# A change to a kernel

A Trainium2 kernel in raw Bass. Each change is traced through the code before it is run; then its result is given, and at the end why.

## The inputs

From the reference program:

~~~python
kernel_name = 'mk_gnn_resnorm_d4_gnn_r64_f66bf6'
~~~

The reference program's inputs, by name, type and shape:

~~~text
x: float32 [100000, 64]
src: int32 [25000]
dst: int32 [25000]
edge_attr_3: float32 [25000, 3]
L0_gnn_Wd1: float32 [3, 64]
L0_gnn_bd1: float32 [64]
L0_gnn_g1: float32 [64]
L0_gnn_b1: float32 [64]
L0_gnn_Wd2: float32 [64, 64]
L0_gnn_bd2: float32 [64]
L0_gnn_g2: float32 [64]
L0_gnn_b2: float32 [64]
L0_gnn_W1: float32 [64, 64]
L0_gnn_W2: float32 [64, 64]
L0_gnn_W3: float32 [64, 64]
L1_gnn_W_l: float32 [64, 64]
L1_gnn_W_r: float32 [64, 64]
L1_gnn_b: float32 [64]
L1_gnn_gamma: float32 [64]
L1_gnn_beta: float32 [64]
L2_gnn_W: float32 [1, 128]
L2_gnn_b: float32 [1]
L3_gnn_W1: float32 [128, 64]
L3_gnn_b1: float32 [128]
L3_gnn_W2: float32 [128, 128]
L3_gnn_b2: float32 [128]
L3_gnn_W3: float32 [64, 128]
L3_gnn_b3: float32 [64]
~~~

## The kernel

This version passes the check below. Parts that the changes do not touch are left out, as marked.

~~~python
import math
import concourse.bass as bass
from concourse import mybir
from contextlib import ExitStack
F32 = mybir.dt.float32
I32 = mybir.dt.int32
BF16 = mybir.dt.bfloat16
ALU = mybir.AluOpType
ACT = mybir.ActivationFunctionType
AX = mybir.AxisListType.X
N = 100000
E = 25000
C = 64
H = 128
P = 128
CT = 4
CE = CT * P
ITERS = -(-E // (2 * CE))
EP = ITERS * 2 * CE
NT = EP // P
ST = 10
NODE_ROWS = 8
DN = P * NODE_ROWS
D_FULL = N // DN
# ... lines 25 to 29 left out
GELU = "gelu_and_others"
LN_EXP = "natural_log_exp_and_others"
# ... lines 32 to 34 left out
    def sb(self, name, shape, dt=F32):
        return self.ctx.enter_context(self.nc.sbuf_tensor(name, shape, dt))
    def dram(self, name, shape, dt=F32):
        return self.nc.dram_tensor(name, shape, dt, kind="Internal").ap()
class Stage:
# ... lines 40 to 45 left out
    def sb(self, name, shape, dt=F32):
        return self.ctx.enter_context(self.nc.sbuf_tensor(f"{self.name}_{name}", shape, dt))
    def ps(self, name, shape, dt=F32):
        return self.ctx.enter_context(self.nc.psum_tensor(f"{self.name}_{name}", shape, dt))
    def sem(self, name):
        s = self.nc.alloc_semaphore(f"{self.name}_{name}")
        self.sems.append(s)
        return s
    def pair(self, name):
        return [self.sem(f"{name}0"), self.sem(f"{name}1")]
# ... lines 56 to 61 left out
def groups(ap, n):
    return ap.rearrange("p (n f) -> p n f", n=n)
def over(ap, f):
    return ap.unsqueeze(2).to_broadcast([ap.shape[0], ap.shape[1], f])
def row(ap, n):
    return ap.rearrange("(a n) -> a n", a=1)
def build(nc, a, out):
    ctx = ExitStack()
    with ctx:
        k = Plan(nc, ctx)
        k.ident = k.sb("ident", [P, P])
        k.ones = k.sb("ones", [P, H])
        k.same = k.sb("same", [P, EP], BF16)
# ... lines 75 to 82 left out
        k.rcount = k.sb("rcount", [P, NT])
        k.ones3 = k.sb("ones3", [3, P], BF16)
        k.parts = k.sb("parts", [9, 2 * H + C], BF16)
        k.eps = k.sb("eps", [P, 4])
        k.minus = k.sb("minus", [P, P])
        k.center = k.sb("center", [P, P])
# ... lines 89 to 95 stand in the diff
        k.wcat = k.sb("wcat", [P, C])
        k.wbn = k.sb("wbn", [P, C])
        k.wbn_r = k.sb("wbn_r", [P, P])
        k.bnrow = k.sb("bnrow", [1, 3, C])
        k.shift = k.sb("shift", [1, NODE_ROWS, C])
        k.w_att_s = k.sb("w_att_s", [P, C])
# ... lines 102 to 112 left out
        k.mlp = k.dram("mlp", (C, EP))
        k.x1 = k.dram("x1", (N, C))
# ... lines 115 to 137 left out
def index_stage(nc, k, a):
    Q = NT // 2
    with Stage(nc, "ix") as g:
# ... lines 141 to 151 left out
        dsteps = g.sem("dsteps"); dturned = g.sem("dturned"); dlogs = g.sem("dlogs"); roots_out = g.sem("roots_out")
        cuts = g.sem("cuts")
# ... lines 154 to 156 left out
        loaded = g.sem("loaded"); ends_in = g.sem("ends_in"); none_in = g.sem("none_in")
        consts = g.sem("consts"); wsteps = g.sem("wsteps"); esteps = g.sem("esteps"); turned = g.sem("turned")
        tables = g.sem("tables"); win_in = g.pair("win_in"); win_used = g.pair("win_used")
        filled = g.sem("filled"); zeros = g.sem("zeros"); made = g.sem("made")
        dstp = a["dstp"]
        with nc.Block() as block:
            n_loads = []
            @block.sync
            def _(sp):
                def load(dst, src):
                    sp.dma_start(dst, src).then_inc(loaded, 16)
                    n_loads.append(1)
# ... lines 169 to 171 left out
                for h in range(2):
                    rows = slice(C * h, C * h + C)
                    load(k.w_logit[0:C, rows], a["L0_gnn_W2"])
                    load(k.w_logit[C:P, rows], a["L0_gnn_W1"])
                    for n, name in enumerate(("g1", "b1", "g2", "b2")):
                        load(k.col[rows, n:n + 1], a["L0_gnn_" + name].rearrange("(n a) -> n a", a=1))
                    load(k.w1[rows, :], a["W1T"])
# ... lines 179 to 187 stand in the diff
                for n, name in enumerate(("b", "gamma", "beta")):
                    load(k.bnrow[:, n, :], row(a["L1_gnn_" + name], C))
                load(k.w_att_s[:, :], a["L2_gnn_W"][:, 0:C].to_broadcast([P, C]))
                load(k.w_att_d[:, :], a["L2_gnn_W"][:, C:P].to_broadcast([P, C]))
                load(k.b_att[:, :], row(a["L2_gnn_b"], 1).to_broadcast([P, 1]))
                load(k.col[:, 4:5], a["L3_gnn_b1"].rearrange("(n a) -> n a", a=1))
# ... lines 194 to 196 left out
                load(k.b1row[:, :], row(a["L3_gnn_b1"], H).to_broadcast([P, H]))
                for at, name, n in ((0, "b1", H), (H, "b2", H), (2 * H, "b3", C)):
                    load(bfull[:, at:at + n], row(a["L3_gnn_" + name], n).to_broadcast([9, n]))
                load(k.b3[:, :], row(a["L3_gnn_b3"], C).to_broadcast([P, C]))
                sp.wait_ge(none_in, 1)
                sp.dma_start(k.where.rearrange("(q n) a -> q (n a)", q=80), none[:, :]).then_inc(filled, 16)
                with sp.Fori(0, ITERS) as j:
                    for b in range(2):
                        sp.wait_ge(win_used[b], j)
                        sp.dma_start(win[b][:, :], row(dstp[bass.ds((2 * j + b) * CE, CE + 1)], CE + 1)
                                     .to_broadcast([P, CE + 1])).then_inc(win_in[b], 16)
                sp.wait_ge(dsteps, 8)
                for n in range(9):
                    sp.dma_start(row(k.roots[n, :], EP).rearrange("a (q e) -> (a q) e", e=2 * P), rcut[n // 3][:, :])\
# ... lines 211 to 215 left out
            def _(pool):
                gp = nc.gpsimd
                gp.memset(none[:, :], NONE).then_inc(none_in, 1)
                gp.memset(k.wd2[:, :], 0.0).then_inc(zeros, 1)
                gp.memset(k.ident[:, :], 0.0)
# ... lines 221 to 225 left out
                gp.memset(k.eps[:, 3:4], 1.0).then_inc(consts, 1)
# ... lines 227 to 230 left out
            def _(pe):
# ... lines 232 to 237 left out
                i.then_inc(turned, 1)
# ... lines 239 to 243 left out
                nc.tensor.matmul(pc[:, :], crow[:, 2, 0:Q], k.ones[0:1, 0:1], start=True, stop=True).then_inc(dturned, 1)
# ... lines 245 to 263 left out
            def _(dve):
# ... lines 265 to 276 left out
                dve.wait_ge(turned, 1)
# ... lines 278 to 347 left out
def reuse(eng, sem, value):
    if not (isinstance(value, int) and value == 0):
        eng.wait_ge(sem, value)
def last_of(j, b):
    return 2 * j + (b + 1)
def mlp_and_gram_stage(nc, k, a):
    with Stage(nc, "mg") as g:
# ... lines 355 to 361 stand in the diff
        zs = [g.sb(f"zs{b}", [P, CT]) for b in range(2)]
        q = g.sb("q", [P, NT])
        act = [g.sb(f"act{b}", [P, CE // 2]) for b in range(2)]
        pz = [g.ps(f"pz{b}", [P, CT * C]) for b in range(2)]
# ... lines 366 to 372 stand in the diff
                e[n, layer] = g.sem(f"{n}{layer}")
# ... lines 374 to 380 stand in the diff
        pG = g.ps("pG", [P, P + 1])
# ... lines 382 to 402 stand in the diff
                        at = bass.ds((2 * j + b) * ST, ST)
                        pool.wait_ge(put_done[b], 16 * ST * j)
                        gp.tensor_copy(stage_i[b][:, :], k.put[:, at])
                        gp.tensor_copy(stage_v[b][:, :], edge[:, at]).then_inc(staged, 1)
                        pool.wait_ge(staged, last_of(j, b))
                        pool.sem_inc(passed, 1)
                        for t in range(ST):
                            gp.indirect_dma_start(
# ... lines 411 to 415 left out
                with pool.Fori(0, NT // (2 * ST)) as j:
                    for b in range(2):
                        at = bass.ds((2 * j + b) * ST, ST)
                        gp.tensor_copy(stage_i[b][:, :], k.src[:, at]).then_inc(staged, 1)
# ... lines 420 to 422 left out
                        for t in range(ST):
                            gp.indirect_dma_start(
                                out=stage_v[b][:, t:t + 1], out_offset=None, in_=k.where,
                                in_offset=bass.IndirectOffsetOnAxis(ap=stage_i[b][:, t:t + 1], axis=0),
                                bounds_check=bound, oob_is_err=False).then_inc(got[b], 16)
                    for b in range(2):
                        pool.wait_ge(got[b], 16 * ST * j + 16 * ST)
                        gp.tensor_copy(k.pos[:, bass.ds((2 * j + b) * ST, ST)], stage_v[b][:, :])\
# ... lines 431 to 449 stand in the diff
                            sp.wait_ge(d["cen"], 2 * q - 2)
                        sp.dma_start(X[w][b][0:p, :], node_rows(a["x"], 2 * q + b, p)).then_inc(x_in[w][b], 16)
# ... lines 452 to 458 stand in the diff
                    load(2 * j + 2, 0)
                    store(2 * j, 0)
                    load(2 * j + 3, 1)
                    store(2 * j + 1, 1)
# ... lines 463 to 468 stand in the diff
                    sp.wait_ge(x1_out[1][b], seen(pairs - 2, 1))
# ... lines 470 to 483 stand in the diff
                        i = t.matmul(pz[b][:, n * P:n * P + P], act[b][:, n * P:n * P + P], k.wd2[:, :],
                                     start=False, stop=n == CT // 2 - 1, skip_group_check=True)
# ... lines 486 to 531 stand in the diff
                    act_.wait_ge(e["sumsq", layer], 2 * ITERS)
                    s.activation(q[:, :], q[:, :], ACT.Ln, scale=1.0 / C, bias=k.eps[:, 0:1]).then_inc(var_ln, 1)
                    act_.wait_ge(var_ln, layer)
                    s.activation(q[:, :], q[:, :], ACT.Exp, scale=-0.5).then_inc(dev, 1)
# ... lines 536 to 563 stand in the diff
                        reuse(act_, d["sumsq"], 2 * q)
                        s.activation(Q[b][0:p, :], Y[w][b][0:p, :], ACT.Square).then_inc(d["sq"], 1)
                    for b, p in enumerate(sizes(q)):
                        act_.wait_ge(d["sumsq"], last_of(q, b))
                        s.activation(st[b][0:p, 1, :], st[b][0:p, 1, :], ACT.Ln, scale=1.0 / C,
                                     bias=k.eps[0:p, 0:1]).then_inc(d["ln"], 1)
# ... lines 570 to 581 stand in the diff
                def center_edges(j, layer):
                    for b in range(2):
                        dve.wait_ge(e["prod", layer], last_of(j, b))
                        v.tensor_reduce(out=zs[b][:, :], in_=groups(pz[b][:, :], CT), op=ALU.add, axis=AX)\
                            .then_inc(e["sum", layer], 1)
                    for b in range(2):
                        dve.wait_ge(e["sum", layer], last_of(j, b))
                        v.scalar_tensor_tensor(groups(z[:, bass.ds((2 * j + b) * CT * C, CT * C)], CT),
                                               over(zs[b][:, :], C), -1.0 / C, groups(pz[b][:, :], CT),
                                               ALU.mult, ALU.add).then_inc(e["cen", layer], 1)
                def sum_edges(j, layer):
                    for b in range(2):
                        dve.wait_ge(e["sq", layer], last_of(j, b))
                        dve.sem_inc(passed_dve, 1)
                        v.tensor_reduce(out=q[:, bass.ds((2 * j + b) * CT, CT)], in_=groups(zq[b][:, :], CT),
# ... lines 597 to 617 stand in the diff
                        dve.wait_ge(x_in[w][b], seen(q, w))
                        v.tensor_reduce(out=st[b][0:p, 0, :], in_=groups(X[w][b][0:p, :], NODE_ROWS),
                                        op=ALU.add, axis=AX).then_inc(d["sum"], 1)
                    for b, p in first:
                        dve.wait_ge(d["sum"], last_of(q, b))
                        v.scalar_tensor_tensor(groups(Y[w][b][0:p, :], NODE_ROWS), over(st[b][0:p, 0, :], C),
                                               -1.0 / C, groups(X[w][b][0:p, :], NODE_ROWS), ALU.mult, ALU.add)\
                            .then_inc(d["cen"], 1)
                    for b, p in second:
                        dve.wait_ge(d["dev"], last_of(r, b))
# ... lines 628 to 646 stand in the diff
                dve.wait_ge(dev, 4)
                v.tensor_tensor(k.gram[0:C, 0:C], pG[0:C, 0:C], lower[:, 0:C], ALU.add)
                v.tensor_tensor(k.gram[0:C, P:P + 1], pG[0:C, P:P + 1], lower[:, C:C + 1], ALU.add)
def node_rows(ap, chunk, parts):
    v = ap[bass.ds(chunk * DN, parts * NODE_ROWS)]
    return v.rearrange("(p n) f -> p (n f)", n=NODE_ROWS)
def attention_stage(nc, k, a):
    with Stage(nc, "at") as g:
        pairs = lambda name, shape, dt=F32: [g.sb(f"{name}{b}", shape, dt) for b in range(2)]
        both = lambda name, shape, dt=F32: [pairs(f"{name}{w}", shape, dt) for w in range(2)]
# ... lines 657 to 664 left out
        S = pairs("S", [P, CE])
        Y = both("Y", [P, 2 * CT * C])
        N1 = pairs("N1", [P, 2 * CT * C])
        Q = pairs("Q", [P, 2 * CT * C])
        Z = pairs("Z", [P, CT * C])
# ... lines 670 to 672 left out
        st = pairs("st", [P, 3, 2 * CT])
# ... lines 674 to 678 left out
        pG = g.ps("pG", [P, P + 1])
        got = [g.pair(f"got{w}_") for w in range(2)]; mlp_in = [g.pair(f"mlp_in{w}_") for w in range(2)]
        s1_out = g.pair("s1_out"); d1_out = g.pair("d1_out")
        e = {n: g.sem(n) for n in ("staged", "passed", "zeros", "starts", "turned", "ends", "anew", "products", "logits", "values",
# ... lines 683 to 695 left out
        with nc.Block() as block:
            @block.gpsimd
            def _(pool):
                gp = nc.gpsimd
                for w in range(2):
                    for b in range(2):
                        gp.memset(W[w][b][:, :], 0.0).then_inc(e["zeros"], 1)
                bound = pool.to_reg(N - 1)
                pool.wait_ge(e["zeros"], 4)
                def gather(q, w):
                    for b in range(2):
                        at = bass.ds((2 * q + b) * CT, CT)
                        if not isinstance(q, int) or q >= 2:
                            pool.wait_ge(e["turned"], 2 * q - 2)
                            pool.wait_ge(e["cen"], 2 * q - 2)
                        gp.tensor_copy(idx[w][b][:, 0:CT], k.src[:, at])
                        gp.tensor_copy(idx[w][b][:, CT:2 * CT], k.dst[:, at]).then_inc(e["staged"], 1)
# ... lines 713 to 729 left out
            def _(sp):
                def load(q, w):
                    for b in range(2):
                        if not isinstance(q, int) or q >= 2:
                            sp.wait_ge(e["weighed"], 2 * q - 2)
                        for h in (low, high):
                            sp.dma_start(V[w][b][h, :], k.mlp[:, bass.ds((2 * q + b) * CE, CE)])\
                                .then_inc(mlp_in[w][b], 16)
                def step(q, r, w):
                    if q is not None:
                        if not isinstance(q, int):
                            load(q + 1, 1 - w)
                        for b in range(2):
                            sp.wait_ge(e["norm"], last_of(q, b))
                            sp.dma_start(one(by_chunk(k.s1), 2 * q + b), ends(N1[b])[:, :, 0, :]).then_inc(s1_out[b], 16)
                    if r is not None:
                        for b in range(2):
                            sp.wait_ge(e["znorm"], last_of(r, b))
                            sp.dma_start(one(by_chunk(k.d1), 2 * r + b), groups(Z[b][:, :], CT)).then_inc(d1_out[b], 16)
# ... lines 749 to 762 left out
            def _(pe):
                t = nc.tensor
                def step(q, r, w):
                    if q is not None:
                        for b in range(2):
# ... lines 768 to 772 left out
                            i.then_inc(e["turned"], 1)
# ... lines 774 to 778 left out
                    if r is not None:
# ... lines 780 to 784 left out
                        for b in range(2):
                            pe.wait_ge(e["masked"], last_of(r, b))
                            for n in range(CT // 2):
                                m = em[b][:, n * P:n * P + P]
                                first = isinstance(r, int) and r == 0 and b == 0 and n == 0
                                end = isinstance(r, int) and r == ITERS - 1 and b == 1 and n == CT // 2 - 1
                                t.matmul(pG[:, 0:P], m, m, start=first, stop=end, skip_group_check=True)
                                i = t.matmul(pG[:, P:P + 1], m, k.ones[:, 0:1], start=False, stop=end,
                                             skip_group_check=True)
# ... lines 794 to 802 left out
            def _(act):
                s = nc.scalar
                s.preload_act_table_set(LN_EXP)
                def step(q, r, w):
                    first = [] if q is None else range(2)
                    second = [] if r is None else range(2)
                    for b in first:
                        act.wait_ge(e["turned"], last_of(q, b))
# ... lines 811 to 815 left out
                    for b in first:
                        act.wait_ge(e["cen"], last_of(q, b))
                        reuse(act, e["sumsq"], 2 * q)
                        s.activation(Q[b][:, :], Y[w][b][:, :], ACT.Square).then_inc(e["sq"], 1)
                    for b in first:
                        act.wait_ge(e["sumsq"], last_of(q, b))
                        s.activation(st[b][:, 1, :], st[b][:, 1, :], ACT.Ln, scale=1.0 / C, bias=k.eps[:, 0:1])\
                            .then_inc(e["ln"], 1)
                    for b in first:
                        act.wait_ge(e["ln"], last_of(q, b))
                        s.activation(st[b][:, 2, :], st[b][:, 1, :], ACT.Exp, scale=-0.5).then_inc(e["dev"], 1)
# ... lines 827 to 833 left out
                    for b in second:
                        act.wait_ge(e["zcen"], last_of(r, b))
                        reuse(act, e["zsumsq"], 2 * r)
                        s.activation(R[b][:, :], Z[b][:, :], ACT.Square).then_inc(e["zsq"], 1)
# ... lines 838 to 851 left out
            def _(dve):
# ... lines 853 to 857 left out
                def step(q, r, w):
# ... lines 859 to 873 left out
                    for b in first:
                        dve.wait_ge(e["sum"], last_of(q, b))
                        v.scalar_tensor_tensor(groups(Y[w][b][:, :], 2 * CT), over(st[b][:, 0, :], C), -1.0 / C,
                                               groups(W[w][b][:, :], 2 * CT), ALU.mult, ALU.add).then_inc(e["cen"], 1)
# ... lines 878 to 882 left out
                    for b in first:
                        dve.wait_ge(e["sq"], last_of(q, b))
                        v.tensor_reduce(out=st[b][:, 1, :], in_=groups(Q[b][:, :], 2 * CT), op=ALU.add, axis=AX)\
                            .then_inc(e["sumsq"], 1)
# ... lines 887 to 912 left out
                    for b in second:
                        dve.wait_ge(e["zsum"], last_of(r, b))
                        v.scalar_tensor_tensor(groups(Z[b][:, :], CT), over(zt[b][:, 0, :], C), -1.0 / C,
                                               groups(Z[b][:, :], CT), ALU.mult, ALU.add).then_inc(e["zcen"], 1)
# ... lines 917 to 927 left out
                    for b in first:
                        dve.wait_ge(e["dev"], last_of(q, b))
                        reuse(dve, s1_out[b], 16 * q)
                        v.tensor_tensor(groups(N1[b][:, :], 2 * CT), groups(Y[w][b][:, :], 2 * CT),
                                        over(st[b][:, 2, :], C), ALU.mult).then_inc(e["norm"], 1)
# ... lines 933 to 979 left out
def override_rows(nc, pool, k, table, width, idx, landing, sems, trips, bound):
    gp = nc.gpsimd
    with pool.Fori(0, trips) as j:
        for b in range(2):
            pool.wait_ge(sems["copied"][b], 16 * j)
            gp.tensor_copy(idx[b][:, :], k.pos[:, bass.ds((2 * j + b) * CT, CT)]).then_inc(sems["staged"], 1)
# ... lines 986 to 995 left out
def mean_stage(nc, k):
    with Stage(nc, "me") as g:
        pairs = lambda name, shape, dt=F32: [g.sb(f"{name}{b}", shape, dt) for b in range(2)]
        both = lambda name, shape, dt=F32: [pairs(f"{name}{w}", shape, dt) for w in range(2)]
        W = both("W", [P, CT * C])
        X = both("X", [P, CE])
        S = pairs("S", [C, CE])
# ... lines 1003 to 1005 left out
        pG = g.ps("pG", [P, P + 1])
# ... lines 1007 to 1010 left out
        with nc.Block() as block:
# ... lines 1012 to 1080 left out
            def _(dve):
# ... lines 1082 to 1088 left out
                def step(q, w):
                    for b in range(2):
                        at = bass.ds((2 * q + b) * CE, CE)
# ... lines 1092 to 1113 left out
def batch_norm_stage(nc, k):
    with Stage(nc, "bn") as g:
# ... lines 1116 to 1119 left out
        prod = g.sem("prod"); steps = g.sem("steps"); ln = g.sem("ln"); fold = g.sem("fold")
# ... lines 1121 to 1178 left out
def update_stage(nc, k):
    Q2 = NT // 2
    G = 2 * CT
    with Stage(nc, "up") as g:
        pairs = lambda name, shape, dt=F32: [g.sb(f"{name}{b}", shape, dt) for b in range(2)]
        both = lambda name, shape, dt=F32: [pairs(f"{name}{w}", shape, dt) for w in range(2)]
# ... lines 1185 to 1194 left out
        st = pairs("st", [P, 5, G])
        sc = pairs("sc", [P, CT])
        dot = g.sb("dot", [P, NT])
        more = g.sb("more", [Q2, 2 * P]); cum = g.sb("cum", [Q2, 2 * P])
# ... lines 1199 to 1210 left out
        with nc.Block() as block:
            @block.sync
            def _(sp):
                def load(q, w, used=True):
                    for b in range(2):
                        i = 2 * q + b
                        if used:
                            sp.wait_ge(e["mixed"], 2 * q + (b - 3))
                        sp.dma_start(ends(X[w][b])[:, :, 0, :], one(by_chunk(k.d1), i)).then_inc(x_in[w][b], 16)
                        sp.dma_start(ends(X[w][b])[:, :, 1, :], one(by_chunk(k.agg), i)).then_inc(x_in[w][b], 16)
                        sp.dma_start(groups(R[w][b][:, :], CT), one(by_chunk(k.s1), i)).then_inc(x_in[w][b], 16)
# ... lines 1222 to 1242 left out
            def _(pe):
                t = nc.tensor
                def turn(q, w, b):
                    pe.wait_ge(x_in[w][b], ring_uses(q, w, 48))
                    reuse(pe, e["flat"], 2 * q)
                    for n in range(CT):
                        t.transpose(pX[b][:, n * P:n * P + P], X[w][b][:, n * P:n * P + P], k.ident[:, :])
                    for n in range(CT // 2):
                        i = t.transpose(pX[b][:, (CT + n) * P:(CT + n) * P + P], R[w][b][:, n * P:n * P + P],
                                        k.ident[:, :])
                    i.then_inc(e["turned"], 1)
# ... lines 1254 to 1274 left out
                def mix(r, w, b):
# ... lines 1276 to 1281 left out
                    t.matmul(pY[b][:, CT * C:], k.ident[:, :], R[w][b][:, :], start=False, stop=True,
                             skip_group_check=True).then_inc(e["mixed"], 1)
# ... lines 1284 to 1312 left out
            def _(act):
# ... lines 1314 to 1338 left out
                def dev(r, b):
# ... lines 1340 to 1374 left out
            def _(dve):
# ... lines 1376 to 1391 left out
                def norm(r, b):
# ... lines 1393 to 1458 left out
def attention2_stage(nc, k):
# ... lines 1460 to 1462 left out
    with Stage(nc, "a2") as g:
        ring = lambda name, shape, dt=F32: [g.sb(f"{name}{w}", shape, dt) for w in range(2)]
        rows = g.sb("rows", [P, NT * C])
# ... lines 1466 to 1470 left out
        S = [g.sb(f"S{b}", [C, CE]) for b in range(2)]
# ... lines 1472 to 1474 left out
        st = g.sb("st", [P, 2, G])
        more, ahead, behind, cumf, cumb, pre_f, pre_b, zero, lg, mf, mb, top, ex, sf, sb_, al = (
            g.sb(n, [Q2, 2 * P]) for n in ("more", "ahead", "behind", "cumf", "cumb", "pre_f", "pre_b", "zero",
                                           "lg", "mf", "mb", "top", "ex", "sf", "sb", "al"))
# ... lines 1479 to 1492 left out
        with nc.Block() as block:
# ... lines 1494 to 1510 left out
                def load(q, w, used=True):
                    if used:
                        sp.wait_ge(e["back"], q - 1)
                    sp.dma_start(groups(D[w][:, :], G), one(by_pair(k.d2), q)).then_inc(own_in[w], 16)
# ... lines 1515 to 1532 left out
            def _(pe):
# ... lines 1534 to 1555 left out
                def turn(q, w):
                    pe.wait_ge(e["scaled"], q + 1)
                    for b in range(2):
                        if not isinstance(q, int) or q >= 1:
                            pe.wait_ge(e["summed"], 2 * q + (b - 1))
                        for n in range(CT):
                            m = (b * CT + n) * C
                            i = t.matmul(pA[b][0:C, n * P:n * P + P], WS[w][:, m:m + C], k.ident[:, :],
                                         start=True, stop=True)
                        i.then_inc(e["turned"], 1)
# ... lines 1566 to 1728 left out
def gcn1_stage(nc, k):
    with Stage(nc, "g1") as g:
        pairs = lambda name, shape, dt=F32: [g.sb(f"{name}{b}", shape, dt) for b in range(2)]
        both = lambda name, shape, dt=F32: [pairs(f"{name}{w}", shape, dt) for w in range(2)]
# ... lines 1733 to 1743 left out
        with nc.Block() as block:
# ... lines 1745 to 1751 left out
                def load(q, w, used=True):
                    for b in range(2):
                        i = 2 * q + b
                        if used:
                            sp.wait_ge(e["turned"], 2 * q + (b - 3))
                        sp.dma_start(ends(W[w][b])[:, :, 0, :], one(by_chunk(k.s3), i)).then_inc(landed[w][b], 16)
                        sp.dma_start(ends(W[w][b])[:, :, 1, :], one(by_chunk(k.d3), i)).then_inc(own_in[w][b], 16)
# ... lines 1759 to 1835 left out
            def _(dve):
# ... lines 1837 to 1839 left out
                def step(q, w):
                    for b in range(2):
                        at = bass.ds((2 * q + b) * CE, CE)
# ... lines 1843 to 1854 left out
def gcn2_stage(nc, k):
    with Stage(nc, "g2") as g:
        pairs = lambda name, shape, dt=F32: [g.sb(f"{name}{b}", shape, dt) for b in range(2)]
        both = lambda name, shape, dt=F32: [pairs(f"{name}{w}", shape, dt) for w in range(2)]
# ... lines 1859 to 1863 left out
        S = pairs("S", [P, CE])
        HS = pairs("HS", [P, CE])
        HD = pairs("HD", [P, CE])
        Z = pairs("Z", [P, 2 * CT * C])
# ... lines 1868 to 1873 left out
        with nc.Block() as block:
# ... lines 1875 to 1980 left out
            def _(dve):
# ... lines 1982 to 1984 left out
                def step(q, w):
                    for b in range(2):
                        at = bass.ds((2 * q + b) * CE, CE)
# ... lines 1988 to 1999 left out
def output_stage(nc, k, out):
    with Stage(nc, "ou") as g:
        pairs = lambda name, shape, dt=F32: [g.sb(f"{name}{b}", shape, dt) for b in range(2)]
        both = lambda name, shape, dt=F32: [pairs(f"{name}{w}", shape, dt) for w in range(2)]
# ... lines 2004 to 2010 left out
        st = pairs("st", [P, 5, CT])
# ... lines 2012 to 2018 left out
        with nc.Block() as block:
# ... lines 2020 to 2045 left out
                def load(q, w, used=True):
                    for b in range(2):
                        i = 2 * q + b
                        if used:
                            sp.wait_ge(e["turned"], 2 * q + (b - 3))
                        sp.dma_start(ends(W[w][b])[:, :, 0, :], one(by_chunk(k.s5), i)).then_inc(landed[w][b], 16)
                        sp.dma_start(ends(W[w][b])[:, :, 1, :], one(by_chunk(k.d5), i)).then_inc(own_in[w][b], 16)
                    for b in range(2):
                        i = 2 * q + b
                        if used:
                            sp.wait_ge(e["totals"], 2 * q + (b - 3))
                        sp.dma_start(rr[w][b][:, :], k.roots[:, bass.ds(i * CE, CE)]).then_inc(own_in[w][b], 16)
                        if used:
                            sp.wait_ge(e["mixed"], 2 * q + (b - 3))
                        sp.dma_start(groups(X3[w][b][:, :], CT), one(by_chunk(k.x3), i)).then_inc(own_in[w][b], 16)
# ... lines 2061 to 2116 left out
            def _(dve):
# ... lines 2118 to 2123 left out
                def step(q, w):
                    for b in range(2):
                        at = bass.ds((2 * q + b) * CE, CE)
# ... lines 2127 to 2168 left out
def dense_stage(nc, k, out):
    with Stage(nc, "de") as g:
        pairs = lambda name, shape, dt=F32: [g.sb(f"{name}{b}", shape, dt) for b in range(2)]
# ... lines 2172 to 2183 left out
        st = pairs("st", [P, 9, G])
# ... lines 2185 to 2206 left out
        with nc.Block() as block:
            @block.sync
            def _(sp):
                def load(q, w):
                    for b in range(2):
                        if not isinstance(q, int) or q >= 2:
                            sp.wait_ge(e["added"], 2 * q - 2)
                        p = sizes(q)[b]
                        sp.dma_start(X[w][b][0:p, :], node_rows(k.x1, 2 * q + b, p)).then_inc(x_in[w][b], 16)
# ... lines 2216 to 2237 left out
            def _(pe):
                t = nc.tensor
                def step(q, r, s, w):
# ... lines 2241 to 2258 left out
                    if r is not None:
# ... lines 2260 to 2266 left out
                        for b in range(2):
                            pe.wait_ge(e["flat3"], last_of(r, b))
                            reuse(pe, e["less"], 2 * r)
                            for h in range(2):
                                rows = slice(h * C, h * C + C)
# ... lines 2272 to 2370 left out
            def _(pool):
                gp = nc.gpsimd
# ... lines 2373 to 2403 left out
                        v.tensor_reduce(out=st[b][p, 0, :], in_=g8(Q, b, p), op=ALU.add, axis=AX).then_inc(e["sumsq"], 1)
# ... lines 2405 to 2471 left out
~~~

## The check

Each version is built for the chip and then run in the instruction-level simulator with its race detector on. The run must end, and the outputs must be finite and agree with the reference within bounds. A version can fail by a data race, a semaphore race, a deadlock, NaN or inf, wrong values, a read of memory that it has not written, or a refusal by the build. The simulator fills memory that was never written with NaN and refuses most reads of bytes that still belong to an earlier tile.

## Change 1, to the kernel above

~~~diff
--- before.py
+++ after.py
@@ -89,7 +89,7 @@
         k.halves = k.sb("halves", [P, 2])
         k.w_logit = k.sb("w_logit", [P, P])
         k.w_value = k.sb("w_value", [P, P])
-        k.wd1 = k.sb("wd1", [4, C])
+        k.wd1 = k.sb("wd1", [100, C])
         k.wd2 = k.sb("wd2", [P, P])
         k.bd2 = k.sb("bd2", [1, CT, C])
         k.col = k.sb("col", [P, 8])
@@ -179,9 +179,9 @@
                     load(k.col[rows, 6:7], a["L3_gnn_b3"].rearrange("(n a) -> n a", a=1))
                     load(k.wd2[rows, rows], a["L0_gnn_Wd2"])
                 load(k.w_value[0:C, C:P], a["L0_gnn_W3"])
-                load(k.wd1[0:3, :], a["L0_gnn_Wd1"])
-                load(k.wd1[3:4, :], row(a["L0_gnn_bd1"], C))
                 for n in range(CT):
+                    load(k.wd1[32 * n:32 * n + 3, :], a["L0_gnn_Wd1"])
+                    load(k.wd1[32 * n + 3:32 * n + 4, :], row(a["L0_gnn_bd1"], C))
                     load(k.bd2[:, n, :], row(a["L0_gnn_bd2"], C))
                 load(k.wcat[0:C, :], a["L1_gnn_W_r"])
                 load(k.wcat[C:P, :], a["L1_gnn_W_l"])
@@ -355,7 +355,8 @@
         edge = g.sb("edge", [P, NT], I32)
         stage_i = [g.sb(f"stage_i{b}", [P, ST], I32) for b in range(2)]
         stage_v = [g.sb(f"stage_v{b}", [P, ST], I32) for b in range(2)]
-        attr = [g.sb(f"attr{b}", [4, CE]) for b in range(2)]
+        quarter = -(-2 * ITERS // 4)
+        attr = g.sb("attr", [P, quarter * CE])
         z = g.sb("z", [P, NT * C], F32)
         zn = [g.sb(f"zn{b}", [P, CT * C]) for b in range(2)]
         zq = [g.sb(f"zq{b}", [P, CT * C]) for b in range(2)]
@@ -366,7 +367,7 @@
         pt = [g.ps(f"pt{b}", [P, CE // 2]) for b in range(2)]
         pos_sems = g.pair("put_done"), g.pair("got"), g.sem("staged"), g.sem("passed"), g.sem("copied")
         ones_in = g.sem("ones_in"); passed_dve = g.sem("passed_dve")
-        attr_in = g.pair("attr_in"); mlp_out = g.pair("mlp_out")
+        attr_in = g.sem("attr_in"); mlp_out = g.pair("mlp_out")
         e = {}
         for layer in (1, 2):
             for n in ("prod", "sum", "cen", "sq", "sumsq", "scaled", "turned", "gelu"):
@@ -374,7 +375,7 @@
         var_ln = g.sem("var_ln"); dev = g.sem("dev")
         X = [[g.sb(f"x{w}{b}", [P, NODE_ROWS * C]) for b in range(2)] for w in range(2)]
         Y = [[g.sb(f"y{w}{b}", [P, NODE_ROWS * C]) for b in range(2)] for w in range(2)]
-        Z = [[g.sb(f"z{w}{b}", [P, NODE_ROWS * C]) for b in range(2)] for w in range(2)]
+        Z = [[g.sb(f"z{w}{b}", [P, NODE_ROWS // 2 * (P + 1)]) for b in range(2)] for w in range(2)]
         Q = [g.sb(f"sq{b}", [P, NODE_ROWS * C]) for b in range(2)]
         st = [g.sb(f"st{b}", [P, 3, NODE_ROWS]) for b in range(2)]
         lower = g.sb("lower", [C, C + 1])
@@ -382,21 +383,22 @@
         x_in = [g.pair(f"x_in{w}_") for w in range(2)]; x1_out = [g.pair(f"x1_out{w}_") for w in range(2)]
         d = {n: g.sem("d_" + n) for n in ("sum", "cen", "sq", "sumsq", "ln", "dev", "norm", "gram")}
         pairs = D_FULL // 2 + 1
-        assert D_FULL % 2 == 1 and pairs % 2 == 1
+        ones_z = g.sem("ones_z")
+        assert D_FULL % 2 == 1 and pairs % 2 == 1 and pairs // 2 + 1 == ITERS
         def sizes(q):
             return (P, D_REST) if isinstance(q, int) and q == pairs - 1 else (P, P)
         def seen(q, w):
             return 8 * q + (8 if w else 16)
+        def twos(tile, p):
+            return groups(tile[0:p, :], NODE_ROWS // 2)[:, :, 0:P]
         with nc.Block() as block:
             @block.gpsimd
             def _(pool):
                 put_done, got, staged, passed, copied = pos_sems
                 gp = nc.gpsimd
-                for b in range(2):
-                    gp.memset(attr[b][:, :], 1.0).then_inc(ones_in, 1)
-                pool.wait_ge(ones_in, 2)
                 gp.iota(edge[:, :], pattern=[[P, NT]], base=0, channel_multiplier=1).then_inc(copied, 1)
                 pool.wait_ge(copied, 1)
+                pool.wait_ge(attr_in, 64)
                 bound = pool.to_reg(N - 1)
                 with pool.Fori(0, NT // (2 * ST)) as j:
                     for b in range(2):
@@ -431,19 +433,6 @@
                             .then_inc(copied, 1)
             @block.sync
             def _(sp):
-                sp.wait_ge(ones_in, 2)
-                with sp.Fori(0, ITERS) as j:
-                    for b in range(2):
-                        sp.wait_ge(e["prod", 1], 2 * j)
-                        sp.dma_start(attr[b][0:3, :], a["attrT"][:, bass.ds((2 * j + b) * CE, CE)])\
-                            .then_inc(attr_in[b], 16)
-                with sp.Fori(0, ITERS) as j:
-                    for b in range(2):
-                        sp.wait_ge(e["gelu", 2], last_of(j, b))
-                        rows = k.mlp[:, bass.ds((2 * j + b) * CE, CE)].rearrange("c (n h e) -> c n h e", h=2, e=P)
-                        for h in range(2):
-                            sp.dma_start(rows[:, :, h, :], groups(act[b][C * h:C * h + C, :], CT // 2))\
-                                .then_inc(mlp_out[b], 16)
                 def load(q, w):
                     for b, p in enumerate(sizes(q)):
                         if not isinstance(q, int) or q >= 2:
@@ -452,7 +441,13 @@
                 def store(q, w):
                     for b, p in enumerate(sizes(q)):
                         sp.wait_ge(d["norm"], last_of(q, b))
-                        sp.dma_start(node_rows(k.x1, 2 * q + b, p), Z[w][b][0:p, :]).then_inc(x1_out[w][b], 16)
+                        sp.dma_start(groups(node_rows(k.x1, 2 * q + b, p), NODE_ROWS // 2), twos(Z[w][b], p))\
+                            .then_inc(x1_out[w][b], 16)
+                sp.wait_ge(ones_in, 1)
+                for h in range(4):
+                    some = min(quarter, 2 * ITERS - h * quarter) * CE
+                    sp.dma_start(attr[32 * h:32 * h + 3, 0:some], a["attrT"][:, h * quarter * CE:h * quarter * CE + some])\
+                        .then_inc(attr_in, 16)
                 load(0, 0)
                 load(1, 1)
                 with sp.Fori(0, pairs // 2 - 1) as j:
@@ -463,6 +458,13 @@
                 load(pairs - 1, 0)
                 for q in range(pairs - 3, pairs):
                     store(q, q % 2)
+                with sp.Fori(0, ITERS) as j:
+                    for b in range(2):
+                        sp.wait_ge(e["gelu", 2], last_of(j, b))
+                        rows = k.mlp[:, bass.ds((2 * j + b) * CE, CE)].rearrange("c (n h e) -> c n h e", h=2, e=P)
+                        for h in range(2):
+                            sp.dma_start(rows[:, :, h, :], groups(act[b][C * h:C * h + C, :], CT // 2))\
+                                .then_inc(mlp_out[b], 16)
                 for b in range(2):
                     sp.wait_ge(mlp_out[b], 32 * ITERS)
                     sp.wait_ge(x1_out[0][b], seen(pairs - 1, 0))
@@ -470,14 +472,19 @@
             @block.tensor
             def _(pe):
                 t = nc.tensor
-                def first_layer(j, b):
-                    pe.wait_ge(e["cen", 1], 2 * j)
-                    for n in range(CT):
-                        i = t.matmul(pz[b][:, n * C:n * C + C], attr[b][:, n * P:n * P + P], k.wd1[:, :],
-                                     start=True, stop=True)
-                    i.then_inc(e["prod", 1], 1)
+                def first_layer(j):
+                    for b in range(2):
+                        reuse(pe, e["cen", 1], 2 * j)
+                        h, at = divmod(2 * j + b, quarter)
+                        rows = slice(32 * h, 32 * h + 4)
+                        for n in range(CT):
+                            i = t.matmul(pz[b][:, n * C:n * C + C],
+                                         attr[rows, at * CE + n * P:at * CE + n * P + P], k.wd1[rows, :],
+                                         start=True, stop=True)
+                        i.then_inc(e["prod", 1], 1)
                 def second_layer(j, b):
-                    pe.wait_ge(e["cen", 2], 2 * j)
+                    pe.wait_ge(e["gelu", 1], last_of(j, b))
+                    reuse(pe, e["cen", 2], 2 * j)
                     t.matmul(pz[b][:, :], k.ones[0:1, :], k.bd2[:, :, :].rearrange("a n c -> a (n c)"),
                              start=True, stop=False, skip_group_check=True)
                     for n in range(CT // 2):
@@ -486,46 +493,49 @@
                     i.then_inc(e["prod", 2], 1)
                 def turn(j, b, layer):
                     pe.wait_ge(e["scaled", layer], last_of(j, b))
-                    pe.wait_ge(e["gelu", layer], 2 * j)
+                    reuse(pe, e["gelu", layer], 2 * j)
                     for n in range(CT // 2):
                         i = t.transpose(pt[b][:, n * P:n * P + P], zn[b][:, n * P:n * P + P], k.ident[:, :])
                     i.then_inc(e["turned", layer], 1)
-                with pe.Fori(0, ITERS) as j:
-                    for b in range(2):
-                        pe.wait_ge(attr_in[b], 16 * j + 16)
-                        first_layer(j, b)
-                with pe.Fori(0, ITERS) as j:
-                    for b in range(2):
-                        turn(j, b, 1)
-                    for b in range(2):
-                        pe.wait_ge(e["gelu", 1], last_of(j, b))
-                        second_layer(j, b)
-                with pe.Fori(0, ITERS) as j:
-                    for b in range(2):
-                        turn(j, b, 2)
                 def gram(q, w):
                     for b, p in enumerate(sizes(q)):
+                        if isinstance(q, int) and q == 0:
+                            pe.wait_ge(ones_z, 4)
                         pe.wait_ge(d["norm"], last_of(q, b))
                         for n in range(NODE_ROWS // 2):
                             first = isinstance(q, int) and q == 0 and b == 0 and n == 0
                             end = isinstance(q, int) and q == pairs - 1 and b == 1 and n == NODE_ROWS // 2 - 1
-                            rows = Z[w][b][0:p, n * P:n * P + P]
-                            t.matmul(pG[:, 0:P], rows, rows, start=first, stop=end, skip_group_check=True)
-                            i = t.matmul(pG[:, P:P + 1], rows, k.ones[0:p, 0:1], start=False, stop=end,
-                                         skip_group_check=True)
+                            rows = Z[w][b][0:p, n * (P + 1):(n + 1) * (P + 1)]
+                            i = t.matmul(pG[:, :], rows[:, 0:P], rows, start=first, stop=end, skip_group_check=True)
                         i.then_inc(d["gram"], 1)
+                pe.wait_ge(attr_in, 64)
+                first_layer(0)
                 gram(0, 0)
-                with pe.Fori(0, pairs // 2 - 1) as j:
+                for j in range(pairs // 2 - 1):
                     gram(2 * j + 1, 1)
+                    first_layer(j + 1)
                     gram(2 * j + 2, 0)
                 gram(pairs - 2, 1)
+                first_layer(ITERS - 1)
                 gram(pairs - 1, 0)
+                for b in range(2):
+                    turn(0, b, 1)
+                with pe.Fori(0, ITERS - 1) as j:
+                    for b in range(2):
+                        second_layer(j, b)
+                    for b in range(2):
+                        turn(j + 1, b, 1)
+                for b in range(2):
+                    second_layer(ITERS - 1, b)
+                with pe.Fori(0, ITERS) as j:
+                    for b in range(2):
+                        turn(j, b, 2)
             @block.scalar
             def _(act_):
                 s = nc.scalar
                 def square_edges(j, b, layer):
                     act_.wait_ge(e["cen", layer], last_of(j, b))
-                    act_.wait_ge(e["sumsq", layer], 2 * j)
+                    reuse(act_, e["sumsq", layer], 2 * j)
                     s.activation(zq[b][:, :], z[:, bass.ds((2 * j + b) * CT * C, CT * C)], ACT.Square)\
                         .then_inc(e["sq", layer], 1)
                 def deviations(layer):
@@ -536,28 +546,11 @@
                 def gelu(j, b, layer):
                     act_.wait_ge(e["turned", layer], last_of(j, b))
                     if layer == 1:
-                        act_.wait_ge(e["prod", 2], 2 * j)
+                        reuse(act_, e["prod", 2], 2 * j)
                     else:
                         act_.wait_ge(mlp_out[b], 32 * j)
                     s.activation(act[b][:, :], pt[b][:, :], ACT.Gelu, scale=k.col[:, 2 * layer - 2:2 * layer - 1],
                                  bias=k.col[:, 2 * layer - 1:2 * layer]).then_inc(e["gelu", layer], 1)
-                s.preload_act_table_set(LN_EXP)
-                with act_.Fori(0, ITERS) as j:
-                    for b in range(2):
-                        square_edges(j, b, 1)
-                deviations(1)
-                s.preload_act_table_set(GELU)
-                with act_.Fori(0, ITERS) as j:
-                    for b in range(2):
-                        gelu(j, b, 1)
-                    for b in range(2):
-                        square_edges(j, b, 2)
-                deviations(2)
-                s.preload_act_table_set(GELU)
-                with act_.Fori(0, ITERS) as j:
-                    for b in range(2):
-                        gelu(j, b, 2)
-                s.preload_act_table_set(LN_EXP)
                 def deviate(q, w):
                     for b, p in enumerate(sizes(q)):
                         act_.wait_ge(d["cen"], last_of(q, b))
@@ -570,12 +563,35 @@
                     for b, p in enumerate(sizes(q)):
                         act_.wait_ge(d["ln"], last_of(q, b))
                         s.activation(st[b][0:p, 2, :], st[b][0:p, 1, :], ACT.Exp, scale=-0.5).then_inc(d["dev"], 1)
+                def squares(j):
+                    for b in range(2):
+                        square_edges(j, b, 1)
+                s.preload_act_table_set(LN_EXP)
                 deviate(0, 0)
+                squares(0)
                 with act_.Fori(0, pairs // 2 - 1) as j:
                     deviate(2 * j + 1, 1)
                     deviate(2 * j + 2, 0)
+                    squares(j + 1)
                 deviate(pairs - 2, 1)
                 deviate(pairs - 1, 0)
+                squares(ITERS - 1)
+                deviations(1)
+                s.preload_act_table_set(GELU)
+                for b in range(2):
+                    gelu(0, b, 1)
+                with act_.Fori(0, ITERS - 1) as j:
+                    for b in range(2):
+                        gelu(j + 1, b, 1)
+                    for b in range(2):
+                        square_edges(j, b, 2)
+                for b in range(2):
+                    square_edges(ITERS - 1, b, 2)
+                deviations(2)
+                s.preload_act_table_set(GELU)
+                with act_.Fori(0, ITERS) as j:
+                    for b in range(2):
+                        gelu(j, b, 2)
             @block.vector
             def _(dve):
                 v = nc.vector
@@ -597,21 +613,10 @@
                                         op=ALU.add, axis=AX).then_inc(e["sumsq", layer], 1)
                 def scale_edges(j, layer):
                     for b in range(2):
-                        dve.wait_ge(e["turned", layer], 2 * j)
+                        reuse(dve, e["turned", layer], 2 * j)
                         v.tensor_tensor(groups(zn[b][:, :], CT), groups(z[:, bass.ds((2 * j + b) * CT * C, CT * C)], CT),
                                         over(q[:, bass.ds((2 * j + b) * CT, CT)], C), ALU.mult)\
                             .then_inc(e["scaled", layer], 1)
-                with dve.Fori(0, ITERS) as j:
-                    center_edges(j, 1)
-                    sum_edges(j, 1)
-                dve.wait_ge(dev, 1)
-                with dve.Fori(0, ITERS) as j:
-                    scale_edges(j, 1)
-                    center_edges(j, 2)
-                    sum_edges(j, 2)
-                dve.wait_ge(dev, 2)
-                with dve.Fori(0, ITERS) as j:
-                    scale_edges(j, 2)
                 def step(q, r, w):
                     first, second = ([] if n is None else list(enumerate(sizes(n))) for n in (q, r))
                     for b, p in first:
@@ -628,19 +633,43 @@
                         if not isinstance(r, int) or r >= 2:
                             dve.wait_ge(d["gram"], 2 * r - 2)
                             dve.wait_ge(x1_out[1 - w][b], seen(r, 1 - w) - 16)
-                        v.tensor_tensor(groups(Z[1 - w][b][0:p, :], NODE_ROWS), groups(Y[1 - w][b][0:p, :], NODE_ROWS),
-                                        over(st[b][0:p, 2, :], C), ALU.mult).then_inc(d["norm"], 1)
+                        v.tensor_tensor(twos(Z[1 - w][b], p).rearrange("p n (h f) -> p n h f", h=2),
+                                        Y[1 - w][b][0:p, :].rearrange("p (n h f) -> p n h f", h=2, f=C),
+                                        st[b][0:p, 2, :].rearrange("p (n h) -> p n h", h=2).unsqueeze(3)
+                                        .to_broadcast([p, NODE_ROWS // 2, 2, C]), ALU.mult).then_inc(d["norm"], 1)
                     for b, p in first:
                         dve.wait_ge(d["sq"], last_of(q, b))
                         v.tensor_reduce(out=st[b][0:p, 1, :], in_=groups(Q[b][0:p, :], NODE_ROWS),
                                         op=ALU.add, axis=AX).then_inc(d["sumsq"], 1)
+                for w in range(2):
+                    for b in range(2):
+                        v.memset(Z[w][b][:, :], 1.0).then_inc(ones_z, 1)
+                dve.wait_ge(ones_z, 4)
+                v.memset(attr[:, :], 1.0).then_inc(ones_in, 1)
                 step(0, None, 0)
+                center_edges(0, 1)
                 step(1, 0, 1)
+                sum_edges(0, 1)
                 with dve.Fori(0, pairs // 2 - 1) as j:
                     step(2 * j + 2, 2 * j + 1, 0)
+                    center_edges(j + 1, 1)
                     step(2 * j + 3, 2 * j + 2, 1)
+                    sum_edges(j + 1, 1)
                 step(pairs - 1, pairs - 2, 0)
+                center_edges(ITERS - 1, 1)
                 step(None, pairs - 1, 1)
+                sum_edges(ITERS - 1, 1)
+                dve.wait_ge(dev, 1)
+                scale_edges(0, 1)
+                with dve.Fori(0, ITERS - 1) as j:
+                    scale_edges(j + 1, 1)
+                    center_edges(j, 2)
+                    sum_edges(j, 2)
+                center_edges(ITERS - 1, 2)
+                sum_edges(ITERS - 1, 2)
+                dve.wait_ge(dev, 2)
+                with dve.Fori(0, ITERS) as j:
+                    scale_edges(j, 2)
                 dve.wait_ge(d["gram"], 2 * pairs)
                 v.memset(k.gram[:, :], 0.0).then_inc(dev, 1)
                 v.tensor_copy(lower[:, :], pG[C:P, C:P + 1]).then_inc(dev, 1)
~~~

### Trace

1. Hunks in order.
- `k.wd1` grows from [4, C] to [100, C].
- Wd1 and bd1 are loaded four times, at partitions 32n..32n+3; `loaded` gets six more loads.
- `attr` becomes one tile [P, quarter*CE].
- `attr_in` becomes one semaphore.
- `Z` tiles become [P, 4*129].
- New `ones_z`, `twos`, an assert; Pool loses the memsets and waits on `attr_in`.
- SP: the attr loop is removed, four attr DMAs are added, `store` uses `twos`, the mlp stores move last.
- PE: `first_layer` reads `attr[rows]`, `k.wd1[rows]`, writes `pz[b]`; `gram` is one matmul into `pG`; new order.
- ACT: `reuse` waits; new order, with `gelu(j+1, b, 1)` ahead of `square_edges(j, b, 2)`.
- DVE: memsets of `Z` and `attr`, a 4-D product into `Z`, new order.

2. Constants. ITERS = ceil(25000/1024) = 25, EP = 25600, NT = 200, D_FULL = 97, pairs = 49. The assert gives 24 + 1 = 25 and holds. quarter = ceil(50/4) = 13, so `attr` has 6656 columns. `some` is 13, 13, 13 and 11 chunks; the last DMA ends at 39*512 + 5632 = 25600, the range the old loop covered. Chunk 49 gives h = 3, at = 10, last column 5631, inside `some`.

3. Space. Old `attr`: 4096 B. New: 26624 B. `Z` grows 64 B, `wd1` nothing per partition. Growth is 22592 B. The printed tiles live in this stage include `same` 51200, `z` 51200, `attr` 26624, X/Y/Z about 24640 and zn/zq/Q/act about 10240, roughly 165 KB. Lines 75 to 82 and 102 to 112 are left out, so the total cannot be formed.

4. Who writes `attr` and `wd1` before the first read? DVE `v.memset(attr[:, :], 1.0).then_inc(ones_in, 1)`, then `sp.wait_ge(ones_in, 1)`, four DMAs, then `pe.wait_ge(attr_in, 64)`. The value 64 is the full count of all four, so sharing the semaphore is unambiguous. Row 32h+3 keeps 1.0 and meets bd1 at row 32n+3. The loads are counted through `n_loads`; the waiting line is left out.

5. Are the new operands legal? `attr[rows]` and `k.wd1[rows]` both start at 0, 32, 64 or 96 with K = 4. The Trainium skill, "TensorE: Matmul & The Clock Gate", lists those four starts as row tile positions. The `gram` matmul has N = 129 fp32 = 516 B, inside one bank; column 128 of each group holds 1.0, ordered by `pe.wait_ge(ones_z, 4)` and `dve.wait_ge(ones_z, 4)`, so `pG[:, P]` is the column sum as before. The DVE product has three free dims on every operand, and index (n, h) maps to node 2n+h in `Y`, `st` and `Z` alike.

6. Row tiles and banks. The Trainium skill, "PSUM — Partial Sum Buffer", says different row tiles must not write one bank at once. The four matmuls into `pz[b]` share one h. At j = 6, b = 0 is chunk 12 (h = 0) and b = 1 is chunk 13 (h = 1), but they go to `pz0` and `pz1`, separate tensors of 1 KiB each. Their bank placement is not in the printed lines; the same holds for `pG`. Successive writes of `pz[b]` are separated by `reuse(pe, e["cen", 1], 2 * j)`, which needs both DVE readers of trip j-1.

7. Does the interleaved first phase make progress? PE: fl(0), g0, g1, fl(1), g2, ... DVE: step(0), center(0), step(1,0), sum(0), step(2,1), center(1), step(3,2), sum(1). ACT: dev0, sq(0), dev1, dev2, sq(1). g1 needs norm of r = 1 from step(2,1), which needs dev1; ACT reaches it after sq(0), which needs center(0), done. center(1) needs fl(1), after g1, and cen1 ≥ 2, done. step(3,2) needs dev2, whose `sumsq` came at the end of step(2,1), and gram ≥ 2. sum(1) needs sq(1), next on ACT. Last trips: fl(24) follows g47, fed by step(48,47); step(None,48) needs dev48 and gram ≥ 94, given by g46. SP `load(2j+2)` waits cen ≥ 4j+2, reached by step(2j) before it is needed. The phase completes.

8. Second phase, first trips. DVE: scale(0,1), then scale(1,1) waits turned1 ≥ 2. PE turn(0,·) gives 2. ACT gelu(0,·) runs. PE second_layer(0,·) needs gelu1 ≥ 1, 2; prod2 reaches 2. turn(1,b) needs scaled ≥ 3, 4 and gelu1 ≥ 2. ACT gelu(1,b) needs prod2 ≥ 2, which protects `act[b]`. DVE center(0,2) needs prod2, sum(0,2) needs square(0). Trip 1: second_layer(1) needs cen2 ≥ 2, given. The last trip, j = 23, and the tails pair up the same way. No cycle appears.

9. Do dropped waits matter? `reuse` skips a wait only for the integer 0, and the old waits at j = 0 were `wait_ge(sem, 0)`, which orders nothing. Each first write of the second phase still needs a chain. `pz[b]` in second_layer(0): its last reader is center(24,1); chain cen1 → square(24) → sumsq1 = 50 → `dev` → scale(0,1) → turn → gelu → PE. Closed. `zq[b]` in square(0,2): ACT waited sumsq1 ≥ 50 earlier. `z` chunk j, written by center(j,2), was read by DVE scale(j,1); chain scaled → turned → gelu → prod2, which center waits on. `q` slice j, written by sum(j,2), has the same chain. It is disjoint from slice j+1, read by scale(j+1,1).

10. Third phase. `zn[b]` in scale(0,2): last reader turn(24,1) precedes gelu(24), prod2 = 50, sumsq2 = 50, `dev` = 2. `pt[b]` in turn(0,2): PE already waited gelu1 ≥ 50. `act[b]` in gelu(0,2): covered through deviations(2). SP reaches the mlp loop after store(48), which depends on the first phase only, so `mlp_out[b] ≥ 32j` is fed.

11. Semaphore values. `dev` counts 1, 2 from ACT, then 3, 4 from DVE after `dve.wait_ge(dev, 2)`; no ACT increment is outstanding then. In the new order `seen(r, 1-w) - 16` and gram ≥ 2r-2 still guard `Z` against its store and its matmul. `ones_z` is waited at its final value 4.

12. Activation tables. The first phase uses Square, Ln, Exp under LN_EXP. deviations(1) now runs there, with GELU loaded after it. The handling of Ln in deviations(2) after GELU is in unchanged order, and Square shares the loop with Gelu in both versions. The Trainium skill, "ScalarE: Activation LUTs", says the compiler places a load before an activation that needs one.

13. Weighing. No printed line leaves an access unordered, no wait is unreachable, and the indices agree. The open risks are the SBUF total after 22 KB of growth and the builder's view of a matmul starting at partition 96, both a refusal, then a bank conflict between row tiles. The riskiest new access is the write of `pz[b]` in second_layer(0), closed by `pe.wait_ge(e["gelu", 1], last_of(j, b))` through the chain in step 9. The version is expected to pass.

Verdict before the run: it passes the check (chance of passing: 69 in 100).

### Result

The version passed the check.

## Why change 1 passed

A near version failed with a data race:

~~~text
PsumBankConflict: PSUM bank conflict (core 0): PE WRITE(mg_pz0) and the earlier PE WRITE(mg_pz0) both use PSUM bank 0, partitions 0-31, and nothing orders them: the earlier instruction is PE instruction #14 and engine PE is only synchronized with PE instructions through #13. PSUM collision: two Tensor Engine matmuls from different row tiles (stationary operands at SBUF partitions 0 and 32, tiling mode 32x128) write the same PSUM bank quadrant (partitions 0-127 and 0-127) without ordering. The PE array runs different row tiles of one tiling mode concurrently; on trn2 this is NRT error 1004 (PSUM_COLLISION) at 4 or more fp32 columns per matmul and silently wrong sums at 1-2 columns.
[cut]
~~~

From that version to this one (the hunks that bear on the fault; 2 others are left out):

~~~diff
--- before.py
+++ after.py
@@ -356,5 +356,6 @@
         stage_i = [g.sb(f"stage_i{b}", [P, ST], I32) for b in range(2)]
         stage_v = [g.sb(f"stage_v{b}", [P, ST], I32) for b in range(2)]
-        attr = g.sb("attr", [P, 2 * ITERS * P])
+        quarter = -(-2 * ITERS // 4)
+        attr = g.sb("attr", [P, quarter * CE])
         z = g.sb("z", [P, NT * C], F32)
         zn = [g.sb(f"zn{b}", [P, CT * C]) for b in range(2)]
@@ -444,7 +445,7 @@
                             .then_inc(x1_out[w][b], 16)
                 sp.wait_ge(ones_in, 1)
-                tiles = a["attrT"].rearrange("r (i n e) -> n r i e", n=CT, e=P)
-                for n in range(CT):
-                    sp.dma_start(attr[32 * n:32 * n + 3, :].rearrange("r (i e) -> r i e", e=P), tiles[n])\
+                for h in range(4):
+                    some = min(quarter, 2 * ITERS - h * quarter) * CE
+                    sp.dma_start(attr[32 * h:32 * h + 3, 0:some], a["attrT"][:, h * quarter * CE:h * quarter * CE + some])\
                         .then_inc(attr_in, 16)
                 load(0, 0)
@@ -475,8 +476,9 @@
                     for b in range(2):
                         reuse(pe, e["cen", 1], 2 * j)
-                        at = (2 * j + b) * P
+                        h, at = divmod(2 * j + b, quarter)
+                        rows = slice(32 * h, 32 * h + 4)
                         for n in range(CT):
-                            rows = slice(32 * n, 32 * n + 4)
-                            i = t.matmul(pz[b][:, n * C:n * C + C], attr[rows, at:at + P], k.wd1[rows, :],
+                            i = t.matmul(pz[b][:, n * C:n * C + C],
+                                         attr[rows, at * CE + n * P:at * CE + n * P + P], k.wd1[rows, :],
                                          start=True, stop=True)
                         i.then_inc(e["prod", 1], 1)
~~~

The rule stands in the message and in the Trainium skill, "PSUM — Partial Sum Buffer", which agree: matmuls from different row tiles of one tiling mode must not write one bank quadrant unordered.

The weak place is `first_layer`, whose operands now start at partitions 0, 32, 64 or 96. The near version had `rows = slice(32 * n, 32 * n + 4)` inside `for n in range(CT)`. Four back-to-back matmuls, 64 columns each, wrote `pz[b]` from four row tiles. The message names `mg_pz0`, bank 0 and stationary operands at partitions 0 and 32, which are n = 0 and n = 1; instruction #14 is likely the n = 0 matmul.

This version lays `attr` out by quarters of chunks and sets `h, at = divmod(2 * j + b, quarter)` and `rows = slice(32 * h, 32 * h + 4)` outside the n loop, so the four matmuls share one row tile.

In `first_layer` the row tile of `pz0` changes only between trips (chunks 12 to 14, 24 to 26, 38 to 40). There `reuse(pe, e["cen", 1], 2 * j)` orders the writes: `cen` follows `sum`, which follows `prod`, raised on the previous trip's last matmul.

At j = 6 and j = 19, b = 0 and b = 1 use different row tiles, and the `reuse` wait between them asks for the same `2 * j` and so does not order them, but they write `pz0` and `pz1`; the checker raised no conflict. The chip was not run.

The trace in hindsight. The forecast was right. Step 6 decided it: "The four matmuls into `pz[b]` share one h", with `reuse(pe, e["cen", 1], 2 * j)` between trips.

Step 13 named the write in second_layer(0) as the riskiest access; the near version's failure lies in `first_layer`, the bank conflict that step 13 ranked last.

Steps 3, 4 and 6 rested on left-out lines or unprinted bank placement, and step 13 left the start at partition 96 open. The result settles these for the build and the simulator: the 22592 B of growth fits, matmul operands at partition 96 are accepted, and `pz0`, `pz1` and `pG` raise no bank conflict.

To carry over. When a change spreads small-K matmul operands over start partitions 0, 32, 64 and 96, list for each PSUM tile which row tile every matmul comes from. Consecutive writes of one tiling mode to one bank quadrant must share a row tile or have between them a semaphore wait that follows the earlier matmul's completion, or an explicit drain.
